# A change to a kernel

A Trainium2 kernel in raw Bass. Each change is traced through the code before it is run; then its result is given, and at the end why.

## The inputs

From the reference program:

~~~python
kernel_name = 'mk_gnn_ffn_d2_gnn_r16_51b405'
~~~

The reference program's inputs, by name, type and shape:

~~~text
x: float32 [6250, 256]
src: int32 [100000]
dst: int32 [100000]
L0_gnn_W1: float32 [256, 256]
L0_gnn_W2: float32 [256, 256]
L0_gnn_b: float32 [256]
L0_ffn_attention_mask: float32 [8, 1, 1, 256]
L0_ffn_wr: float32 [256, 1]
L0_ffn_br: float32 [1]
L0_ffn_w1: float32 [256, 1024]
L0_ffn_b1: float32 [1024]
L0_ffn_w2: float32 [1024, 256]
L0_ffn_b2: float32 [256]
L1_gnn_W: float32 [256, 256]
L1_gnn_att_src: float32 [8, 32]
L1_gnn_att_dst: float32 [8, 32]
L1_gnn_bias: float32 [256]
L1_gnn_W_res: float32 [256, 256]
L1_gnn_ln1_g: float32 [256]
L1_gnn_ln1_b: float32 [256]
L1_gnn_ln2_g: float32 [256]
L1_gnn_ln2_b: float32 [256]
L1_gnn_ffn_w1: float32 [256, 1024]
L1_gnn_ffn_b1: float32 [1024]
L1_gnn_ffn_w2: float32 [1024, 256]
L1_gnn_ffn_b2: float32 [256]
L1_ffn_Wr: float32 [256, 8]
L1_ffn_br: float32 [8]
L1_ffn_W1: float32 [8, 256, 256]
L1_ffn_b1: float32 [8, 256]
L1_ffn_g1: float32 [8, 256]
L1_ffn_be1: float32 [8, 256]
L1_ffn_m1: float32 [8, 256]
L1_ffn_v1: float32 [8, 256]
L1_ffn_W2: float32 [8, 256, 256]
L1_ffn_b2: float32 [8, 256]
L1_ffn_g2: float32 [8, 256]
L1_ffn_be2: float32 [8, 256]
L1_ffn_m2: float32 [8, 256]
L1_ffn_v2: float32 [8, 256]
L1_ffn_Wo: float32 [8, 256, 256]
L1_ffn_bo: float32 [8, 256]
~~~

## The kernel

This version passes the check below. Parts that the changes do not touch are left out, as marked.

~~~python
from collections import namedtuple
from contextlib import ExitStack
import numpy as np
import concourse.bass as bass
from concourse import mybir
F32 = mybir.dt.float32
F32R = mybir.dt.float32r
BF16 = mybir.dt.bfloat16
I32 = mybir.dt.int32
U32 = mybir.dt.uint32
ALU = mybir.AluOpType
ACT = mybir.ActivationFunctionType
AX = mybir.AxisListType
P = 128
N = 6250
NT = 49
NP = NT * P
# ... lines 18 to 22 left out
NW = 66
DEV = 44
NJ = 196
NS = 2 * NJ
Q = 32
# ... lines 28 to 38 left out
RP = 6
RW = 5
RV = 4
RN = 4
# ... lines 43 to 57 left out
RA = 10
# ... lines 59 to 71 left out
    def wait_ge(self, sem, value):
        if self.seen.get(id(sem), 0) < value:
            self.seen[id(sem)] = value
            self.eng.wait_ge(sem, value)
# ... lines 76 to 82 left out
    def done(self, ins):
        self.eng.wait_ge(self.sem, self.mark(ins))
# ... lines 85 to 90 left out
        ins = pe.matmul(ps, lhs(p), rhs(q), start=(first and i == 0), stop=(last and i == 2), skip_group_check=True)
# ... lines 92 to 102 left out
    own.mark(v.scalar_tensor_tensor(out=TA[:, sl], in0=TA[:, sl], scalar=0.25, in1=TA[:, sl],
                                    op0=ALU.mult, op1=ALU.mult))
# ... lines 105 to 114 left out
TW = [tile_windows(t) for t in range(NT)]
def tiles_of(w):
    of = [t for t in range(NT) if w in TW[t]]
    return of[0], of[-1]
def ready_after(w):
    return [t for t in range(NT) if TW[t][-1] == w]
def prep_alloc(nc, sb):
    b = Bag()
    b.DI = sb("DI", [P, 784], I32)
    b.it32 = sb("it32", [P, 512], I32)
    b.iob = sb("iob", [P, P], BF16)
# ... lines 126 to 132 stand in the diff
    b.HIb = sb("HIb", [P, 784], BF16)
    b.DF = sb("DF", [P, 792])
# ... lines 135 to 151 left out
    b.DQ = sb("DQ", [P, 4 * NW])
# ... lines 153 to 172 left out
def prep_sp(nc, c, b, S, A):
    sp = nc.sync
    xv, t0v = nodes(A["x"]), nodes(c.tab0)
    sp.dma_start(c.SRCL[:, :], A["src"]).then_inc(S.src_in, 16)
    for i in (0, 2, 4, 6):
        sp.dma_start(c.X[:, 7 * i:7 * i + 7, :], xv[:, 7 * i:7 * i + 7, :]).then_inc(c.x_in[i], 16)
    sp.dma_start(b.QH[:, :], A["quarters"].partition_broadcast(P)).then_inc(S.dst_in, 16)
    sp.dma_start(b.NH[:, :], A["quarter_rows"]).then_inc(S.dst_in, 16)
    sp.dma_start(b.DROW[:, :], A["dst_rows"]).then_inc(S.rows_in, 16)
    sp.dma_start(b.HBi[:, :], A["row_heads"]).then_inc(S.rows_in, 16)
# ... lines 183 to 188 stand in the diff
        sp.dma_start(t0v[:, 7 * i:7 * i + 7, :], c.ACC[:, 7 * i:7 * i + 7, :]).then_inc(S.tab0_out, 16)
    sp.wait_ge(S.row_rel, 4)
    sp.dma_start(c.relrow, b.DRB[:, :]).then_inc(S.row_out, 16)
    sp.wait_ge(S.wa_lo, 1)
    sp.dma_start(c.wad, b.WA[:, :, :, :].bitcast(F32)).then_inc(S.wa_out, 16)
# ... lines 194 to 199 stand in the diff
    for i in (1, 3, 5):
        a.dma_start(c.X[:, 7 * i:7 * i + 7, :], xv[:, 7 * i:7 * i + 7, :]).then_inc(c.x_in[i], 16)
    a.dma_start(b.DI[:, :], A["dst"]).then_inc(S.dst_in, 16)
    for i in range(7):
        sl = slice(7 * i, 7 * i + 7)
        a.wait_ge(c.x_in[i], 16)
# ... lines 206 to 213 left out
        ins = a.activation(c.ACC[:, k, :], c.X[:, k, :], ACT.Square, bias=b.NM[:, k:k + 1], accum_out=b.SSQ[:, k:k + 1])
# ... lines 215 to 225 left out
    a.wait_ge(S.w_t, 1)
# ... lines 227 to 230 left out
def prep_pool(nc, c, b, S, A):
# ... lines 232 to 239 left out
    po.wait_ge(S.row_num, 2)
    for i in range(4):
        to, of = (x[:, :].rearrange("w (i r) -> w i r", i=3)[:, :, P * i:P * i + P] for x in (b.DRB, b.DRF))
        po.tensor_scalar(to, of, b.HB[:, i:i + 1], None, ALU.subtract).then_inc(S.row_rel, 1)
def prep_pe(nc, c, b, S):
    pe, PB = nc.tensor, c.PB
# ... lines 246 to 251 left out
    pe.wait_ge(S.ident, 1)
    pe.wait_ge(S.w_in, 48)
# ... lines 254 to 256 left out
    ins.then_inc(S.w_t, 1)
    pe.wait_ge(S.w_t_out, 1)
    pe.wait_ge(S.atb, 1)
# ... lines 260 to 263 left out
    ins.then_inc(S.wa_mm, 1)
def prep_dve(nc, c, b, S):
    v, PB = nc.vector, c.PB
# ... lines 267 to 272 stand in the diff
    v.tensor_copy(c.iotaf[:, :], b.it32[:, 0:P])
    v.tensor_copy(c.pidx[:, :], b.it32[:, P:P + 1])
# ... lines 275 to 277 left out
    own.done(v.tensor_copy(b.WB[:, :], b.it32[:, 320:320 + NW]))
    v.tensor_scalar(c.identr[:, :], c.iotaf[:, :], c.pidx[:, 0:1], None, ALU.is_equal).then_inc(S.ident, 1)
# ... lines 280 to 308 left out
    on.wait_ge(S.w_in, 48)
# ... lines 310 to 312 left out
    ins.then_inc(S.atb, 1)
# ... lines 314 to 318 left out
    own.done(v.tensor_scalar(b.RW[:, :], b.it32[:, P:P + 1], Q - 1, None, ALU.bitwise_and))
# ... lines 320 to 322 left out
    heads = b.BQ[:, 0:4 * NW].rearrange("p (w u) -> p w u", u=4)
    v.tensor_tensor(c.REL[:, :].rearrange("p (w i u) -> p w i u", w=NW, u=4),
# ... lines 325 to 338 stand in the diff
def prep(nc, c, A):
# ... lines 340 to 346 stand in the diff
    prep_pe(nc, c, b, S)
    prep_dve(nc, c, b, S)
    nc.all_engine_barrier()
    st.close()
def general_targets(nc, c, b, G, A):
    dst = b.WIN[:, :, :].rearrange("p a b -> p (a b)")[:, 0:NG]
    nc.sync.dma_start(dst.bitcast(I32), A["dst"]).then_inc(G.row, 16)
    nc.vector.wait_ge(G.row, 16)
    nc.vector.tensor_copy(dst, dst.bitcast(I32)).then_inc(G.sum, 1)
    nc.all_engine_barrier()
    nc.gpsimd.sem_clear(G.row)
    nc.gpsimd.sem_clear(G.sum)
    nc.all_engine_barrier()
    return dst
def general_source_pool(po, c, b, G, g, row, table):
    po.tensor_copy(b.IX[:, 0:1], c.SRCL[:, bass.ds(g, 1)]).then_inc(G.sum, 1)
    po.wait_ge(G.sum, 1)
    po.indirect_dma_start(row, None, table, bass.IndirectOffsetOnAxis(ap=b.IX[:, 0:1].bitcast(U32), axis=0)).then_inc(G.row, 16)
# ... lines 365 to 367 left out
    po.sem_clear(G.sum)
def general_first_dve_tile(v, c, b, G, t):
    v.tensor_scalar(b.OR[:, 0, :, :].rearrange("p a n -> p (a n)"), c.iotaf[:, :], b.RL[:, 0:1], None,
                    ALU.is_equal).then_inc(G.onehot, 1)
    v.wait_ge(G.sum, 1)
# ... lines 373 to 399 left out
def pick_views(b):
    flat, at = b.G[:, :, :, :].rearrange("p a b c -> p (a b c)"), 0
    q = Bag()
    def part(n):
# ... lines 404 to 419 left out
    PB = c.PB
# ... lines 421 to 438 left out
    v.tensor_scalar(q.CJ, q.WK, q.NONE, None, ALU.is_ge, ALU.add, accum_out=q.CN).then_inc(S.part, 1)
# ... lines 440 to 473 left out
    PB = c.PB
# ... lines 475 to 480 left out
    own.done(v.scalar_tensor_tensor(out=q.RK, in0=q.RK, scalar=q.NEED, in1=q.EQ, op0=ALU.is_lt, op1=ALU.mult))
    own.done(v.tensor_tensor(q.GT, q.GT, q.RK, ALU.add))
    v.tensor_tensor(c.WSEL[:, :], q.GT, c.WT[:, :], ALU.mult).then_inc(S.selected, 1)
def first_plan(fast, pieces):
# ... lines 485 to 488 left out
    def units():
        waiting = []
        for u in range(NS):
            if u % 2 == 0:
                plan.append(("edges", u // 2))
            n, at = divmod(u - SPLIT0, SPLITS)
# ... lines 495 to 501 left out
                waiting.extend(x for t in ready_after(u // 6) for x in (("shift", t), ("tile", t)))
# ... lines 503 to 576 left out
    return plan if fast else [(step, n) for n in range(NPIECE) for step in SPLIT_STEPS.values()] + plan
# ... lines 578 to 584 left out
        ins = po.tensor_scalar(c.ACC[:, k, :], c.ACC[:, k, :], c.WSEL[:, k:k + 1], None, ALU.mult)
    own.done(ins)
    for k in tiles:
        ins = po.tensor_tensor(c.X[:, k, :], c.X[:, k, :], c.ACC[:, k, :], ALU.add)
# ... lines 589 to 609 left out
        ins = v.tensor_scalar(b.OS[:, i, :], c.iotaf[:, :], c.NODE[:, w:w + 1], float(-P * t), ALU.subtract, ALU.is_equal)
# ... lines 611 to 648 left out
    b.G = sb("G", [P, RU, 2, 257])
    b.OR = sb("OR", [P, RH, 4, Q])
    b.WIN = sb("WIN", [P, RW, 257])
    b.OS = sb("OS", [P, 4, P])
# ... lines 653 to 683 left out
    sp = nc.sync
# ... lines 685 to 689 left out
def first_sp(nc, c, b, S, A, plan, pieces, fast):
    sp = nc.sync
    on = Awaited(sp)
# ... lines 693 to 699 left out
    for step, *x in plan:
        if step == "piece":
            n, = x
            on.wait_ge(S.w_lo, len(pieces))
            if n:
                on.wait_ge(S.piece_out, 32 * n)
# ... lines 706 to 708 left out
            sp.dma_start(dst, src).then_inc(S.piece_in, 16)
        elif step == "piece_out":
            n, = x
            on.wait_ge(S.piece_lo, n + 1)
            sp.dma_start(c.msplit[n][:, 0:512], b.FWs[:, 1, :]).then_inc(S.piece_out, 16)
            sp.dma_start(c.msplit[n][:, 512:1024], b.FWs[:, 0, :]).then_inc(S.piece_out, 16)
        elif not fast:
            continue
        elif step == "edges":
            u, = x
# ... lines 719 to 733 stand in the diff
    for s in range(NS):
        if s >= RU:
            on.wait_ge(S.edge_mm, (s - RU) // 2 + 1)
        for q in range(2):
            po.indirect_dma_start(b.G[:, s % RU, q, 0:256], None, c.tab0, bass.IndirectOffsetOnAxis(
                ap=c.SRCL[:, 2 * s + q:2 * s + q + 1].bitcast(U32), axis=0)).then_inc(pair_in(S, s), 16)
def first_pool_updates(nc, c, S):
    po = nc.gpsimd
    on = Awaited(po)
    on.wait_ge(S.selected, 1)
    own = Own(po, S.pool)
    for g in range(EARLY, BESIDE):
        on.wait_ge(S.taken, half_of(GROUPS[g][-1]) + 1)
# ... lines 747 to 751 left out
def first_pe(nc, c, b, S, plan, pieces, fast):
    pe, PB = nc.tensor, c.PB
    on = Awaited(pe)
    free = {}
    chosen = pick_views(b)
    for step, *x in plan:
        if step == "edges":
            u, = x
            w, first, last = u // 3, u % 3 == 0, u % 3 == 2 or u == NJ - 1
# ... lines 761 to 843 left out
def first_dve(nc, c, b, S, plan, pieces, fast):
    v, PB = nc.vector, c.PB
    on = Awaited(v)
    own = Own(v, S.dve)
    ACC, X = c.ACC, c.X
    chosen, sums = pick_views(b), 0
    def onehot(u):
        if u >= NJ:
            return
        if u >= RH:
            on.wait_ge(S.edge_mm, u - RH + 1)
        one_hots(v, c, b.OR[:, u % RH, :, :], u).then_inc(S.onehot, 1)
    def weights(i):
# ... lines 857 to 859 left out
        v.tensor_tensor(b.FW[1][:, sl], b.FWs[:, i % 2, :], b.FW[0][:, sl].bitcast(F32), ALU.subtract).then_inc(S.w_lo, 1)
# ... lines 861 to 868 left out
    for step, *x in plan:
        if step == "piece_lo":
            n, = x
            on.wait_ge(S.piece_hi, n + 1)
            v.tensor_tensor(b.FWs[:, 0, :].bitcast(F32R), b.FWs[:, 0, :], b.FWs[:, 1, :], ALU.subtract).then_inc(S.piece_lo, 1)
# ... lines 874 to 878 left out
            onehot(u + 2)
        elif step == "shift":
# ... lines 881 to 887 stand in the diff
            f = b.UV[:, k % 2, 1, :]
            if fast:
                on.wait_ge(S.sums, k + 1)
            if k >= 2:
                on.wait_ge(S.uv_t, k - 1)
            own.done(norm(v, f, X[:, k, :], k, c.MEAN, c.RSTD))
            v.tensor_scalar(b.MSK[:, k % 4:k % 4 + 1], b.CNT[:, k:k + 1], 0.0, None, ALU.is_gt)
# ... lines 895 to 898 left out
        elif step == "uv_lo":
# ... lines 900 to 903 left out
            v.tensor_tensor(b.UVr[1][:, :], PB[2][:, :], b.UVr[0][:, :].bitcast(F32), ALU.subtract).then_inc(S.uv_lo, 1)
# ... lines 905 to 958 left out
        elif step == "wsum":
            h, = x
            sums = h + 1
# ... lines 962 to 1014 left out
def first_act(nc, c, b, S, plan):
    a, PB = nc.scalar, c.PB
    on = Awaited(a)
    on.wait_ge(S.consts, 80)
    for step, *x in plan:
# ... lines 1020 to 1060 left out
        elif step == "turn_rows":
# ... lines 1062 to 1066 left out
            a.copy(halved(b.YT[0][:, r, :], n), halved(PB[2][:, :], n)).then_inc(S.rows_hi, 1)
        elif step == "hidden":
# ... lines 1069 to 1076 left out
            if q >= 3:
                on.wait_ge(S.out_mm, q - 2)
            a.copy(b.HT[0][:, q % 3, 0:n], b.TF[:, q % 2, 0:n]).then_inc(S.ht_hi, 1)
def first_layer(nc, c, A):
    st = ExitStack()
    b = first_alloc(nc, lambda n, s, dt=F32: st.enter_context(nc.sbuf_tensor(n, s, dt)))
# ... lines 1083 to 1089 stand in the diff
        if fast:
            first_pool(nc, c, b, S)
        else:
            general_first(nc, c, b, G, A)
        first_pool_updates(nc, c, S)
        first_sp(nc, c, b, S, A, plan, pieces, fast)
        first_pe(nc, c, b, S, plan, pieces, fast)
# ... lines 1097 to 1101 left out
def both_ways(nc, c, body):
    nc.all_engine_barrier()
    flag = nc.values_load_multi_w_load_instructions(c.FLAG[0:1, 0:1], min_val=0, max_val=1,
                                                    skip_runtime_bounds_check_because="0 or 1")[1][0]
# ... lines 1106 to 1148 left out
    sp = nc.sync
# ... lines 1150 to 1152 left out
    for part in range(2):
# ... lines 1154 to 1190 left out
    on = Awaited(po)
    own = Own(po, S.pool)
# ... lines 1193 to 1203 left out
    pe, PB = nc.tensor, c.PB
    on = Awaited(pe)
# ... lines 1206 to 1233 left out
    a, PB = nc.scalar, c.PB
    on = Awaited(a)
# ... lines 1236 to 1270 left out
def attend_dve(nc, c, b, S, plan):
    v, PB = nc.vector, c.PB
    on = Awaited(v)
    own = Own(v, S.dve)
    ACC, X = c.ACC, c.X
# ... lines 1276 to 1327 left out
    own.done(v.scalar_tensor_tensor(out=b.LK[:, :, :], in0=b.AD[:, :, 8:16], scalar=0.2, in1=b.AD[:, :, 8:16],
                                    op0=ALU.mult, op1=ALU.max))
    own.done(v.tensor_tensor(b.ND[:, :, 0:8], b.AD[:, :, 8:16], b.LK[:, :, :], ALU.subtract))
    v.scalar_tensor_tensor(out=b.ND[:, :, 8:16], in0=b.AD[:, :, 8:16], scalar=0.2, in1=b.LK[:, :, :],
                           op0=ALU.mult, op1=ALU.subtract).then_inc(S.nd, 1)
# ... lines 1333 to 1338 left out
    v.tensor_tensor(b.NDS[:, :, 32:48], b.ND[:, :, :], b.NDS[:, :, 16:32], ALU.subtract).then_inc(S.nd_lo, 1)
# ... lines 1340 to 1343 left out
    S = named(nc, c, "att", "dve pool affine_in bias_in zero updated we_in gw_in var std rows z_t z_out z_hi z_lo prod "
                            "bias xd_out h_out a_out res res_out0 res_out1 res_out2 res_out3 tab1_out top top_mm em ns nd nd_exp nd_lo nd_out head_in")
# ... lines 1346 to 1354 left out
    st.close()
def nd_in(S, r):
# ... lines 1357 to 1362 stand in the diff
    return (S.self_in0, S.self_in1, S.self_in2, S.self_in3)[t % 4]
def x_slot(t):
# ... lines 1365 to 1367 left out
def piece_in(S, q):
    return (S.mw_in0, S.mw_in1, S.mw_in2, S.mw_in3, S.mw_in4, S.mw_in5)[q % RQ]
def edge_stream(fast):
# ... lines 1371 to 1377 stand in the diff
        if tok[0] == "add":
            t = tok[1]
            if t + 2 < NT:
                out.append((("fetch_self", t + 2), 0.0))
            if t + 1 < NT:
                out.append((("self", t + 1), 0.4))
            if t == LGROUPS[g][-1]:
# ... lines 1385 to 1391 stand in the diff
    put(("rowhot", 0), 0.0)
    put(("row", RO), 0.0)
    put(("rowhot", 1), 0.0)
    put(("row", RO + 1), 0.0)
    put(("self", 0), 0.0)
    put(("factors", 0), 0.6)
    for i in range(NJ + 1):
        if i == 2:
            put(("constants",), 0.0)
        if i < NJ:
            if i % 3 == 0 and i // 3 + 2 < NW:
                put(("window", i // 3 + 2), 0.0)
            put(("weight", i), 0.4)
            put(("weigh", i), 1.2)
            if i + 2 < NJ:
                put(("onehot", i + 2), 0.2)
# ... lines 1408 to 1438 stand in the diff
    tiles, h = LGROUPS[g], LHALF[g]
    nh = (len(tiles) + 1) // 2
    yield ("fetch_x", g), 0.0, ()
    yield ("shares", g), 0.5, ()
    for i, k in enumerate(tiles):
        yield ("node", g, i, k), 1.4, ()
# ... lines 1445 to 1466 left out
    late = {1: (("xrows_lo", g),), 2: (("logit", g),), 3: (("share", g),), 5: (("bo_add", g, 5),), 6: (("bo_add", g, 6),)}
# ... lines 1468 to 1496 left out
def last_plan(fast):
# ... lines 1498 to 1500 left out
    def behind(late):
        def put(item):
            step, *x = item[0]
            for n, (age, follower) in enumerate(late):
                late[n] = (age + 1, follower)
            due = [n for n, (age, follower) in enumerate(late) if age > 1 or needed_by(step, x, follower)]
            if due:
                plan.extend(follower for age, follower in late[:due[-1] + 1])
                del late[:due[-1] + 1]
            plan.append(item[0])
            late.extend((0, follower) for follower in item[2])
        return put
    for s in range(len(LGROUPS) + 2):
# ... lines 1514 to 1518 left out
        put = (lambda item: plan.append(item[0]), behind(late_nodes), behind(late_experts))
        whole = [sum(c for _, c, _ in x) + 1e-9 for x in lists]
        done, at = [0.0, 0.0, 0.0], [0, 0, 0]
# ... lines 1522 to 1543 left out
    if step in ("turn_rows", "rows"):
        return late[0] == "rows_lo"
    if step == "pause":
        return late[0] in ("rows_lo", "xrows_lo", "share")
    if step == "prepare":
        return late[0] == "xrows_lo" and x[1] >= 2 or late[0] == "logit" and x[1] >= 3
    return step in ("mom2_a", "fetch_x") and late[0] in ("taken", "ht_lo")
def with_weights(plan):
# ... lines 1552 to 1557 left out
    at, early = {}, plan.index(("affine",))
# ... lines 1559 to 1566 left out
    bank, turn = {}, 0
    for step, *x in plan:
        keys = []
        if step in ("turn_rows", "hidden", "layer"):
# ... lines 1571 to 1583 left out
def added_counts():
    n, at = 0, {}
# ... lines 1586 to 1595 left out
def last_alloc(nc, sb):
# ... lines 1597 to 1599 left out
    b.AR = sb("AR", [P, RA, D])
    b.G = sb("G8", [P, RP, 4, 272])
    b.OR2 = sb("OR2", [P, RL, 4, Q])
# ... lines 1603 to 1610 stand in the diff
    b.b2c = sb("b2c", [P, 2])
    b.RI = sb("RI", [P, 2, D])
    b.RD = sb("RD", [P, 4, 8])
# ... lines 1614 to 1639 left out
    b.G = sb("Gg", [P, 2, 272])
    b.WG = sb("WGg", [P, 264])
    b.OR = sb("ORg", [P, P])
    b.WIN = sb("WINg", [P, 4, 264])
    b.E1 = sb("E1g", [P, 16])
# ... lines 1645 to 1649 left out
    own = Own(v, G.step)
# ... lines 1651 to 1675 left out
def general_second(nc, c, G, A):
# ... lines 1677 to 1686 left out
    with nc.Fori(0, NG) as g:
        general_source_pool(nc.gpsimd, c, b, G, g, b.G[:, 0, :], c.tab1)
        own = Own(v, G.step)
# ... lines 1690 to 1700 left out
        with nc.Fori(0, NT) as t:
# ... lines 1702 to 1705 left out
            nc.gpsimd.sem_clear(G.sum)
# ... lines 1707 to 1711 left out
def last_sp(nc, c, b, S, A, plan, fast, out):
    sp = nc.sync
# ... lines 1714 to 1720 stand in the diff
        if step == "constants":
            last_consts_sp(sp, b, S, A)
        elif step == "window":
            w, = x
            if w % 2 == 0:
                first = nc.values_load_multi_w_load_instructions(
                    c.HEAD[0:1, 4 * w:4 * w + 8], engines=[mybir.EngineType.SP], min_val=0, max_val=N - 1,
                    skip_runtime_bounds_check_because="a node's number")[1]
            if w >= RN:
                on.wait_ge(S.nd_mm, last_unit(w - RN) + 1)
            for u in range(4):
                sp.dma_start(b.NDW[:, w % RN, u, :], c.ndt[bass.ds(first[4 * (w % 2) + u], Q), :].rearrange(
                    "n (a c) -> (n a) c", a=3)).then_inc(nd_in(S, w % RN), 16)
        elif step == "row":
            j, = x
            if j >= RO:
# ... lines 1737 to 1748 stand in the diff
                on.wait_ge(S.rows, LHALF_OF[t - RA] + 1)
            sp.dma_start(b.AR[:, t % RA, :], own_rows[:, t, 0:256]).then_inc(slot_in(S, t), 16)
        elif step == "fetch_x":
# ... lines 1752 to 1756 left out
            at = x_slot(t)
            sp.dma_start(b.XR[:, at:at + n, :], xdv[:, t:t + n, :]).then_inc(S.x_in0 if g % 2 == 0 else S.x_in1, 16)
# ... lines 1759 to 1763 left out
        elif step == "weights":
# ... lines 1765 to 1767 left out
            sp.dma_start(b.MW[:, q % RQ, :, :].rearrange("p a n -> p (a n)").bitcast(F32), c.msplit[piece]).then_inc(piece_in(S, q), 16)
        elif step == "store":
# ... lines 1770 to 1772 left out
            at, full = x_slot(t), n - (t + n == NT)
            sp.dma_start(out[P * t:P * (t + full), :].rearrange("(t p) d -> p t d", p=P),
                         b.XR[:, at:at + full, :]).then_inc(stored(S, g), 16)
            if full < n:
                sp.dma_start(out[P * (NT - 1):N, :], b.XR[0:N - P * (NT - 1), at + full, :]).then_inc(S.stored_end, 16)
# ... lines 1778 to 1787 left out
def output_done(on, S, it):
    on.wait_ge(S.out_mm, products_upto(it))
def products_upto(it):
    return sum((len(LGROUPS[i // 8]) + 1) // 2 for i in range(it + 1))
def last_pool(nc, c, b, S):
    po = nc.gpsimd
    on = Awaited(po)
    for j in range(NJ):
        if j >= RP:
            on.wait_ge(S.edge_mm, j - RP + 1)
        for u in range(4):
            po.indirect_dma_start(b.G[:, j % RP, u, :], None, c.tab1, bass.IndirectOffsetOnAxis(
                ap=c.SRCL[:, 4 * j + u:4 * j + u + 1].bitcast(U32), axis=0)).then_inc(g_in(S, j % RP), 16)
def last_pe(nc, c, b, S, plan):
# ... lines 1802 to 1808 stand in the diff
    def weights(it, l):
        q = slot_of[it, l]
        on.wait_ge(piece_in(S, q), 16 * (q // RQ + 1))
        return q % RQ
    for step, *x in plan:
        if step == "sum":
            j, = x
            if j < NJ:
                w, first, last = j // 3, j % 3 == 0, j % 3 == 2 or j == NJ - 1
                on.wait_ge(S.onehot, j + 1)
                on.wait_ge(S.product, j + 1)
                if first and w:
                    on.wait_ge(S.evac, w)
                for u in range(4):
                    ins = pe.matmul(PB[2][Q * u:Q * u + Q, 0:264], b.OR2[:, j % RL, u, :], b.G[:, j % RP, u, 0:264],
                                    start=first, stop=last)
                ins.then_inc(S.edge_mm, 1)
# ... lines 1826 to 1854 stand in the diff
            on.wait_ge(S.rows, h + 1)
            bank(to)
            for kk in range(2):
                for i in range(len(half)):
                    ins = pe.transpose(PB[to][:, 256 * kk + P * i:256 * kk + P * i + P], b.YM[:, i, P * kk:P * kk + P],
                                       c.ident[:, :])
# ... lines 1861 to 1873 left out
        elif step == "output":
            h, m = x
            half, q, w = LHALVES[h], 8 * h + m, 2048 + D * m
            if m == 0:
                if h:
                    on.wait_ge(S.taken, h)
# ... lines 1880 to 1953 left out
        elif step == "products":
# ... lines 1955 to 1965 left out
            ins.then_inc(S.out_mm, 1)
            free[to] = (S.out_add, ADDED[it, h, len(tiles) - 1])
def last_act(nc, c, b, S, plan):
    a, PB = nc.scalar, c.PB
    on = Awaited(a)
    bank_of = rounds_of(plan)
    for step, *x in plan:
# ... lines 1973 to 1978 left out
            on.wait_ge(S.affine, 1)
        elif step == "evac":
# ... lines 1981 to 1988 stand in the diff
            on.wait_ge(S.var, g + 1)
            a.activation(c.TMPC[:, sl], c.TMPA[:, sl], ACT.Sqrt).then_inc(S.std, 1)
        elif step == "mom2_b":
            g, = x
            sl = slice(LGROUPS[g][0], LGROUPS[g][-1] + 1)
            on.wait_ge(S.xvar, g + 1)
            a.activation(c.TMPC[:, sl], c.TMPA[:, sl], ACT.Sqrt).then_inc(S.xstd, 1)
        elif step == "turn_rows":
# ... lines 1997 to 2009 left out
            a.copy(halved(b.YT[0][:, r, :], n), halved(b.TY[:, :], n)).then_inc(S.rows_hi, 1)
# ... lines 2011 to 2036 left out
        elif step == "logit":
            g, = x
            L = len(LGROUPS[g])
# ... lines 2040 to 2062 left out
def last_dve_consts(v, on, own, c, b, S):
# ... lines 2064 to 2072 left out
        ins = v.tensor_tensor(b.BIA[:, l, :], b_, be_, ALU.add)
# ... lines 2074 to 2080 left out
    own.done(v.scalar_tensor_tensor(out=b.BO3[:, :], in0=high, scalar=b.bom[:, 0:1], in1=low, op0=ALU.mult, op1=ALU.add))
    wr = b.WRs[:, :].rearrange("p (k n) -> p k n", k=2)
    own.done(v.tensor_copy(b.WRr[:, :, 0, :], wr))
    v.tensor_tensor(b.WRr[:, :, 1, :], wr, b.WRr[:, :, 0, :].bitcast(F32), ALU.subtract).then_inc(S.router, 1)
def last_dve(nc, c, b, S, plan, fast):
    v, PB = nc.vector, c.PB
    on = Awaited(v)
    own = Own(v, S.dve)
    AR, XR = b.AR, b.XR
    bank_of = rounds_of(plan)
    def rowhot(j):
        on.wait_ge(row_in(S, j), 16 * (j // RO + 1))
        if j >= 2:
            on.wait_ge(S.nd_mm, j - 1)
        v.tensor_scalar(b.OT[:, j % 2, :], b.ROW[:, j % RO, :], c.pmod[0:3 * Q, 0:1], None,
                        ALU.is_equal).then_inc(S.rowhot, 1)
    for step, *x in plan:
        if step == "affine":
            last_dve_consts(v, on, own, c, b, S)
        elif step == "rowhot":
            rowhot(*x)
        elif step == "weight":
# ... lines 2103 to 2110 stand in the diff
        elif step == "weigh":
            j, = x
            on.wait_ge(own.sem, weights_done)
            row = b.G[:, j % RP, :, 0:256].rearrange("p u (h d) -> p u h d", h=8)
            v.tensor_tensor(row, row, b.G[:, j % RP, :, 256:264].unsqueeze(3).to_broadcast([P, 4, 8, 32]),
                            ALU.mult).then_inc(S.product, 1)
        elif step == "onehot":
            j, = x
            if j >= RL:
                on.wait_ge(S.edge_mm, j - RL + 1)
            one_hots(v, c, b.OR2[:, j % RL, :, :], j).then_inc(S.onehot, 1)
        elif step == "self":
            t, = x
# ... lines 2124 to 2142 stand in the diff
            if fast:
                on.wait_ge(S.sums, t[-1] + 1)
# ... lines 2145 to 2162 left out
        elif step in ("mom_a", "mom2_a"):
            g, = x
            moments_a(v, on, c, own, stats_done, own.sem, slice(LGROUPS[g][0], LGROUPS[g][-1] + 1), c.MEAN)
        elif step in ("mom_b", "mom2_b"):
            g, = x
            moments_b(v, on, c, own, slice(LGROUPS[g][0], LGROUPS[g][-1] + 1)).then_inc(S.var if step == "mom_b" else S.xvar, 1)
        elif step in ("mom_c", "mom2_c"):
# ... lines 2170 to 2232 left out
        elif step == "logit":
            g, = x
            L = len(LGROUPS[g])
            lg = b.LG[:, 0:L, :]
            on.wait_ge(S.logit_mm, g + 1)
            sums = PB[bank_of["prepare", g, 2]][:, 0:16 * L].rearrange("p (i e) -> p i e", e=16)
# ... lines 2239 to 2272 left out
        elif step == "h_lo":
# ... lines 2274 to 2278 left out
            v.tensor_tensor(b.H[l][1][:, m, 0:n], b.TM[:, m, 0:n], b.H[l][0][:, m, 0:n].bitcast(F32),
                            ALU.subtract).then_inc(S.h2_lo if l else S.h1_lo, 1)
        elif step == "out_add":
            it, h = x
            g, e = divmod(it, 8)
            for i, k in enumerate(LGROUPS[g][2 * h:2 * h + 2]):
                on.wait_ge(S.out_mm, products_upto(it) - (len(LGROUPS[g]) > 2 and h == 0))
# ... lines 2286 to 2293 left out
def last_consts_sp(sp, b, S, A):
# ... lines 2295 to 2300 left out
    sp.dma_start(b.brr[:, :], A["L1_ffn_br"].partition_broadcast(P)).then_inc(S.consts, 16)
    for i in range(3):
# ... lines 2303 to 2309 stand in the diff
                             "mw_in0 mw_in1 mw_in2 mw_in3 mw_in4 mw_in5 h1_mm h2_mm h1_relu h2_relu h1_hi h2_hi h1_lo "
                             "h2_lo out_mm out_add shared stored0 stored1 stored2 stored_end")
    G = named(nc, c, "lastg", "row onehot sum step own out")
    def body(fast):
        plan = last_plan(fast)
        if not fast:
# ... lines 2316 to 2338 left out
def program(nc, A, out):
# ... lines 2340 to 2343 left out
    top, rows, late = ExitStack(), ExitStack(), ExitStack()
    def space(stack, side="left"):
        return lambda n, s, dt=F32: stack.enter_context(nc.sbuf_tensor(n, s, dt, side=side))
    sb = space(top, "right")
    c.identr = sb("identr", [P, P], F32R)
    c.ident = c.identr[:, :].bitcast(F32)
# ... lines 2350 to 2357 left out
    c.FLAG = sb("FLAG", [1, 2], I32)
# ... lines 2359 to 2365 left out
    c.PB = [ctx.enter_context(nc.psum_tensor(f"PB{i}", [P, 512], F32)) for i in range(8)]
    c.tab0 = nc.dram_tensor("tab0", (NP, 256), F32, kind="Internal").ap()
    c.tab1 = nc.dram_tensor("tab1", (NP, 272), F32, kind="Internal").ap()
    c.ndt = nc.dram_tensor("ndt", (NP + P, 48), BF16, kind="Internal").ap()
    c.relrow = nc.dram_tensor("relrow", (NW, WU), BF16, kind="Internal").ap()
# ... lines 2371 to 2377 stand in the diff
    c.X = space(rows)("X", [P, NT, D])
    c.ACC = space(rows)("ACC", [P, NT, D])
    prep(nc, c, A)
    c.WT = space(late)("WT", [P, NT])
    first_layer(nc, c, A)
    late.close()
    give_back(nc, c)
    c.GW = [space(top, "right")("GWh", [P, 4096], F32R), space(top, "right")("GWl", [P, 4096], F32R)]
    c.DEN = space(top, "right")("DEN", [P, NT, 8])
    c.HEAD = space(top, "right")("HEAD", [1, 4 * NW + 1], I32)
# ... lines 2388 to 2410 left out
def layout(inputs):
# ... lines 2412 to 2414 left out
    first = first_edges()
# ... lines 2416 to 2438 left out
~~~

## The check

Each version is built for the chip and then run in the instruction-level simulator with its race detector on. The run must end, and the outputs must be finite and agree with the reference within bounds. A version can fail by a data race, a semaphore race, a deadlock, NaN or inf, wrong values, a read of memory that it has not written, or a refusal by the build. The simulator fills memory that was never written with NaN and refuses most reads of bytes that still belong to an earlier tile.

## Change 1, to the kernel above

~~~diff
--- before.py
+++ after.py
@@ -126,7 +126,10 @@
     b.IOK = sb("IOK", [P, P, KB], BF16)
     b.WB = sb("WB", [P, NW])
     b.DV = sb("DV", [P, NW])
-    b.FL = sb("FL", [P, 2])
+    b.FL = sb("FL", [P, 5])
+    b.D1 = sb("D1", [P, 4 * NW - 3])
+    b.D2 = sb("D2", [P, NW - 1, 2])
+    b.ZERO = sb("ZERO", [P, 264])
     b.LOi = sb("LOi", [P, 784], I32)
     b.HIi = sb("HIi", [P, 784], I32)
     b.LOb = sb("LOb", [P, 784], BF16)
@@ -183,6 +186,11 @@
     sp.dma_start(b.WW[:, :, :], A["L1_gnn_W"].rearrange("(k p) n -> p k n", p=P)).then_inc(S.w_in, 16)
     sp.dma_start(b.ATC[:, :, :], A["attc"]).then_inc(S.w_in, 16)
     sp.dma_start(b.HM[:, :, :], A["headmask"]).then_inc(S.w_in, 16)
+    sp.wait_ge(S.zeros, 1)
+    sp.wait_ge(c.x_in[6], 16)
+    for part in c.part:
+        sp.dma_start(part.rearrange("(p k) n -> p k n", p=P), b.ZERO[:, :].unsqueeze(1).to_broadcast(
+            [P, (NP + P) // P, 264])).then_inc(S.zero_out, 16)
     for i in range(7):
         sp.wait_ge(S.table, i + 1)
         sp.wait_ge(S.table_a, i + 1)
@@ -194,6 +202,7 @@
     sp.wait_ge(S.tab0_out, 112)
     sp.wait_ge(S.row_out, 16)
     sp.wait_ge(S.wa_out, 16)
+    sp.wait_ge(S.zero_out, 32)
 def prep_act(nc, c, b, S, A):
     a = nc.scalar
     xv = nodes(A["x"])
@@ -267,6 +276,7 @@
     on = Awaited(v)
     own = Own(v, S.dve)
     v.memset(b.EPS[:, :], 1e-5).then_inc(S.eps, 1)
+    v.memset(b.ZERO[:, :], 0.0).then_inc(S.zeros, 1)
     on.wait_ge(S.iota, 1)
     own.done(v.tensor_copy(b.iob[:, :], b.it32[:, 0:P]))
     v.tensor_copy(b.IOK[:, :, :], b.iob[:, :].unsqueeze(2).to_broadcast([P, P, KB]))
@@ -325,14 +335,19 @@
                     b.DF[:, :].rearrange("p (w i u) -> p w i u", w=NW, u=4),
                     heads.unsqueeze(2).to_broadcast([P, NW, 3, 4]), ALU.subtract)
     v.tensor_tensor(b.DQ[:, :], b.BQ[:, 1:4 * NW + 1], b.BQ[:, 0:4 * NW], ALU.subtract)
+    v.tensor_tensor(b.D2[:, :, :], heads[:, 0:NW - 1, 2:4], heads[:, 0:NW - 1, 0:2], ALU.subtract)
     own.done(v.tensor_tensor(b.DV[:, :], heads[:, :, 0], b.WB[:, :], ALU.subtract))
     own.done(v.scalar_tensor_tensor(out=b.DV[:, :], in0=b.DV[:, :], scalar=-1.0, in1=b.DV[:, :], op0=ALU.mult, op1=ALU.max))
-    v.tensor_scalar(b.DQ[:, :], b.DQ[:, :], float(Q - 1) + 0.5, None, ALU.is_gt)
+    v.tensor_scalar(b.D1[:, :], b.DQ[:, 0:4 * NW - 3], 0.5, None, ALU.is_lt)
+    v.tensor_scalar(b.D2[:, :, :], b.D2[:, :, :], float(Q) - 0.5, None, ALU.is_lt)
     own.done(v.tensor_scalar(b.DV[:, :], b.DV[:, :], float(DEV) + 0.5, None, ALU.is_gt))
+    own.done(v.tensor_scalar(b.DQ[:, :], b.DQ[:, :], float(Q - 1) + 0.5, None, ALU.is_gt))
     v.tensor_reduce(b.FL[:, 0:1], b.DV[:, :], AX.X, ALU.max)
-    own.done(v.tensor_reduce(b.FL[:, 1:2], b.DQ[:, :], AX.X, ALU.max))
-    own.done(v.tensor_tensor(b.FL[:, 0:1], b.FL[:, 0:1], b.FL[:, 1:2], ALU.max))
-    own.done(v.tensor_copy(c.FLAG[0:1, 0:1], b.FL[0:1, 0:1]))
+    v.tensor_reduce(b.FL[:, 1:2], b.D1[:, :], AX.X, ALU.max)
+    v.tensor_reduce(b.FL[:, 2:3], b.D2[:, :, :].rearrange("p w u -> p (w u)"), AX.X, ALU.max)
+    own.done(v.tensor_reduce(b.FL[:, 3:4], b.DQ[:, :], AX.X, ALU.max))
+    own.done(v.tensor_reduce(b.FL[:, 4:5], b.FL[:, 0:4], AX.X, ALU.max))
+    own.done(v.tensor_copy(c.FLAG[0:1, 0:1], b.FL[0:1, 4:5]))
     on.wait_ge(S.wa, 1)
     own.done(v.tensor_copy(b.WA[:, 0, :, :], b.WAf[:, :, :]))
     v.tensor_tensor(b.WA[:, 1, :, :], b.WAf[:, :, :], b.WA[:, 0, :, :].bitcast(F32), ALU.subtract).then_inc(S.wa_lo, 1)
@@ -340,7 +355,7 @@
     st = ExitStack()
     b = prep_alloc(nc, lambda n, s, dt=F32: st.enter_context(nc.sbuf_tensor(n, s, dt)))
     S = named(nc, c, "prep", "dve iota eps src_in dst_in ol hist deg degroot summed mean squares std scale table table_a tab0_out "
-                           "w_in ident w_t w_t_out atb wa_mm wa wa_lo wa_out rows_in row_num row_rel row_out")
+                           "w_in ident w_t w_t_out atb wa_mm wa wa_lo wa_out rows_in row_num row_rel row_out zeros zero_out")
     prep_sp(nc, c, b, S, A)
     prep_act(nc, c, b, S, A)
     prep_pool(nc, c, b, S, A)
@@ -719,15 +734,7 @@
             for i in (2 * u, 2 * u + 1):
                 if i < len(pieces):
                     fetch(i)
-        elif step == "shift":
-            t, = x
-            n = len(TW[t])
-            on.wait_ge(S.shift, t + 1)
-            sp.dma_start(c.osd[t][:, 0:P * n], b.OS[:, 0:n, :].rearrange("p a n -> p (a n)")).then_inc(S.shift_out, 16)
     on.wait_ge(S.piece_out, 32 * NPIECE)
-    if not fast:
-        return
-    on.wait_ge(S.shift_out, 16 * NT)
 def first_pool(nc, c, b, S):
     po = nc.gpsimd
     on = Awaited(po)
@@ -881,7 +888,6 @@
             t, = x
             if t:
                 on.wait_ge(S.tile_mm, t)
-                on.wait_ge(S.shift_out, 16 * t)
             tile_shifts(v, c, b, t).then_inc(S.shift, 1)
         elif step == "inputs":
             k, = x
@@ -1083,7 +1089,7 @@
     pieces = first_pieces(A)
     S = named(nc, c, "l1", "dve consts w_in0 w_in1 w_lo pair_in0 pair_in1 pair_in2 pair_in3 pair_in4 pair_in5 pair_in6 edge_mm onehot evac shift tile_mm sums uv uv_t uv_hi uv_lo "
                            "uv_mm et emb ssq length var std rows rows_t rows_hi rows_lo wsum hid gelu ht_hi ht_lo "
-                           "out_mm taken part total shift_out piece_in piece_hi piece_lo piece_out selected pool xvar xstd")
+                           "out_mm taken part total piece_in piece_hi piece_lo piece_out selected pool xvar xstd")
     G = named(nc, c, "l1g", "row onehot sum")
     def body(fast):
         plan = first_plan(fast, len(pieces))
@@ -1357,6 +1363,12 @@
     return (S.nd_in0, S.nd_in1, S.nd_in2, S.nd_in3)[r]
 def row_in(S, j):
     return (S.row_in0, S.row_in1)[j % RO]
+def quarters_of(w):
+    return 4 if w < NW - 1 else 2
+def placed_upto(w):
+    return 16 * sum(quarters_of(i) for i in range(w + 1))
+def sum_in(S, t):
+    return (S.sum_in0, S.sum_in1)[t % 2]
 def last_unit(w):
     return min(3 * w + 2, NJ - 1)
 def slot_in(S, t):
@@ -1371,7 +1383,7 @@
     out, parts, g = [], [], 0
     if not fast:
         return [[(("fetch_self", t), 0.1) for t in tiles] for tiles in LGROUPS]
-    waiting, done_window = [], []
+    waiting, coming = [], []
     def put(tok, cost):
         nonlocal out, g
         out.append((tok, cost))
@@ -1385,7 +1397,7 @@
                 parts.append(out)
                 out, g = [], g + 1
     for tok in (("row", 0), ("window", 0), ("row", 1), ("window", 1), ("fetch_self", 0),
-                ("shift", 0), ("fetch_self", 1), ("residual", 0), ("residual", 1)):
+                ("fetch_self", 1), ("residual", 0), ("residual", 1)):
         put(tok, 0.0)
     for j in range(2):
         put(("onehot", j), 0.0)
@@ -1408,31 +1420,29 @@
                 put(("rowhot", i + 2), 0.5)
                 if i + 2 + RO < NJ:
                     put(("row", i + 2 + RO), 0.0)
-        late = waiting[:1]
-        for t in late:
-            put(("tile", t), 1.3)
-            if t + 1 < NT:
-                put(("shift", t + 1), 0.0)
+        for t in coming:
+            put(("add", t), 1.0)
+        coming = waiting[:1]
+        for t in coming:
+            put(("fetch_sums", t), 0.0)
         del waiting[:1]
+        if i + 1 < NJ:
+            put(("factors", i + 1), 0.0)
         if i:
-            put(("sum", i - 1), 1.2)
+            put(("sum", i - 1), 1.8)
             if i % 3 == 0 or i == NJ:
                 w = (i - 1) // 3
                 put(("evac", w), 0.3)
-                done_window = [w]
+                put(("place", w), 0.0)
                 waiting.extend(ready_after(w))
-        for t in late:
-            put(("add", t), 0.6)
-        if i + 1 < NJ:
-            put(("factors", i + 1), 0.6)
-        for w in done_window:
-            put(("evac_lo", w), 0.5)
-        done_window = []
-    for t in waiting:
-        put(("tile", t), 1.3)
-        if t + 1 < NT:
-            put(("shift", t + 1), 0.0)
-        put(("add", t), 0.6)
+    for t in coming:
+        put(("add", t), 1.0)
+    for n, t in enumerate(waiting):
+        if n == 0:
+            put(("fetch_sums", t), 0.0)
+        if n + 1 < len(waiting):
+            put(("fetch_sums", waiting[n + 1]), 0.0)
+        put(("add", t), 1.0)
     parts[-1].extend(out)
     return parts
 def node_stream(g):
@@ -1603,8 +1613,8 @@
     b.OT = sb("OT", [3 * Q, 2, 512], BF16)
     b.ROW = sb("ROW", [3 * Q, RO, 512], BF16)
     b.NDW = sb("NDW", [3 * Q, RN, 4, 16], BF16)
-    b.WIN = [sb("WIN2h", [P, RV, 264], F32R), sb("WIN2l", [P, RV, 264], F32R)]
-    b.OS = sb("OS2", [P, 4, P], F32R)
+    b.WIN = sb("WIN2", [P, RV, 264])
+    b.SUMS = [sb("SUMa", [P, 2, 264]), sb("SUMb", [P, 2, 264])]
     b.E1 = sb("E1", [P, 4, 16])
     b.fb1 = sb("gb1", [P, 8])
     b.g2c = sb("g2c", [P, 2])
@@ -1714,7 +1724,7 @@
     on = Awaited(sp)
     rdv, xdv = nodes(c.resd), nodes(c.xd)
     own_rows = nodes(c.tab1) if fast else nodes(c.accd)
-    first = []
+    first, heads = [], []
     slots = [key for step, *x in plan if step == "weights" for q, piece, key in [x]]
     on.wait_ge(c.nd_out, 32)
     for step, *x in plan:
@@ -1737,12 +1747,25 @@
                 on.wait_ge(S.rowhot, j - RO + 1)
             sp.dma_start(b.ROW[:, j % RO, :], c.relrow[j // 3, 512 * (j % 3):512 * (j % 3) + 512].partition_broadcast(3 * Q)).then_inc(
                 row_in(S, j), 16)
-        elif step == "shift":
+        elif step == "place":
+            w, = x
+            if w % 2 == 0:
+                heads = nc.values_load_multi_w_load_instructions(
+                    c.HEAD[0:1, 4 * w:4 * w + 8], engines=[mybir.EngineType.SP], min_val=0, max_val=N - 1,
+                    skip_runtime_bounds_check_because="a node's number")[1]
+            on.wait_ge(S.evac, w + 1)
+            if w:
+                on.wait_ge(S.placed, placed_upto(w - 1))
+            for u in range(quarters_of(w)):
+                sp.dma_start(c.part[u % 2][bass.ds(heads[4 * (w % 2) + u], Q), :], b.WIN[Q * u:Q * u + Q, w % RV, :]).then_inc(
+                    S.placed, 16)
+        elif step == "fetch_sums":
             t, = x
-            n = len(TW[t])
-            if t:
-                on.wait_ge(S.tile_mm, t)
-            sp.dma_start(b.OS[:, 0:n, :].rearrange("p a n -> p (a n)").bitcast(F32), c.osd[t][:, 0:P * n]).then_inc(S.shift, 16)
+            on.wait_ge(S.placed, placed_upto(TW[t][-1]))
+            if t >= 2:
+                on.wait_ge(S.sums, t - 1)
+            for i in range(2):
+                sp.dma_start(b.SUMS[i][:, t % 2, :], c.part[i][P * t:P * t + P, :]).then_inc(sum_in(S, t), 16)
         elif step == "fetch_self":
             t, = x
             if t >= RA:
@@ -1802,7 +1825,6 @@
     pe, PB = nc.tensor, c.PB
     on = Awaited(pe)
     free, bank_of, slot_of = {}, rounds_of(plan), piece_slots(plan)
-    tiles_done, factors = 0, 0
     def bank(i):
         if i in free:
             on.wait_ge(*free[i])
@@ -1826,29 +1848,14 @@
         elif step == "factors":
             i, = x
             on.wait_ge(S.rowhot, i + 1)
-            if i:
-                on.wait_ge(S.factor, i)
-            if tiles_done:
-                on.wait_ge(S.sums, tiles_done)
-            w = i // 3
+            if i >= 2:
+                on.wait_ge(S.factor, i - 1)
+            w, at = i // 3, 64 * (i % 2)
             on.wait_ge(nd_in(S, w % RN), 64 * (w // RN + 1))
             for u in range(4):
-                ins = pe.matmul(PB[1][:, 16 * u:16 * u + 16], b.OT[:, i % 2, P * u:P * u + P], b.NDW[:, w % RN, u, :],
+                ins = pe.matmul(PB[1][:, at + 16 * u:at + 16 * u + 16], b.OT[:, i % 2, P * u:P * u + P], b.NDW[:, w % RN, u, :],
                                 start=True, stop=True)
             ins.then_inc(S.nd_mm, 1)
-            factors = i + 1
-        elif step == "tile":
-            t, = x
-            on.wait_ge(S.shift, 16 * (t + 1))
-            on.wait_ge(S.evac, TW[t][-1] + 1)
-            on.wait_ge(S.factor, factors)
-            if t:
-                on.wait_ge(S.sums, t)
-            for i, w in enumerate(TW[t]):
-                pe.matmul(PB[1][:, 0:264], b.OS[:, i, :], b.WIN[0][:, w % RV, :], start=(i == 0), stop=False)
-                ins = pe.matmul(PB[1][:, 0:264], b.OS[:, i, :], b.WIN[1][:, w % RV, :], start=False, stop=(w == TW[t][-1]))
-            ins.then_inc(S.tile_mm, 1)
-            tiles_done = t + 1
         elif step == "turn_rows":
             h, = x
             half, to = LHALVES[h], bank_of[step, h]
@@ -1981,8 +1988,8 @@
             w, = x
             on.wait_ge(S.edge_mm, min(3 * w + 3, NJ))
             if w >= RV:
-                on.wait_ge(S.tile_mm, tiles_of(w - RV)[1] + 1)
-            a.copy(b.WIN[0][:, w % RV, :], PB[2][:, 0:264]).then_inc(S.win_hi, 1)
+                on.wait_ge(S.placed, placed_upto(w - RV))
+            a.copy(b.WIN[:, w % RV, :], PB[2][:, 0:264]).then_inc(S.evac, 1)
         elif step == "mom_b":
             g, = x
             sl = slice(LGROUPS[g][0], LGROUPS[g][-1] + 1)
@@ -2103,8 +2110,8 @@
             j, = x
             on.wait_ge(g_in(S, j % RP), 64 * (j // RP + 1))
             on.wait_ge(S.nd_mm, j + 1)
-            v.tensor_tensor(b.E1[:, :, :], b.G[:, j % RP, :, 256:272], PB[1][:, 0:64].rearrange("p (u c) -> p u c", u=4),
-                            ALU.mult).then_inc(S.factor, 1)
+            factors = PB[1][:, 64 * (j % 2):64 * (j % 2) + 64].rearrange("p (u c) -> p u c", u=4)
+            v.tensor_tensor(b.E1[:, :, :], b.G[:, j % RP, :, 256:272], factors, ALU.mult).then_inc(S.factor, 1)
             on.wait_ge(S.factor, j + 1)
             own.mark(v.tensor_tensor(b.G[:, j % RP, :, 256:264], b.E1[:, :, 0:8], b.E1[:, :, 8:16], ALU.max))
             weights_done = own.n
@@ -2124,19 +2131,14 @@
             hk = AR[:, t % RA, :].rearrange("p (h d) -> p h d", h=8)
             on.wait_ge(slot_in(S, t), 16 * (t // 4 + 1))
             v.tensor_tensor(hk, hk, c.DEN[:, t, :].unsqueeze(2).to_broadcast([P, 8, 32]), ALU.mult).then_inc(S.weighed_self, 1)
-        elif step == "evac_lo":
-            w, = x
-            on.wait_ge(S.win_hi, w + 1)
-            if w >= RV:
-                on.wait_ge(S.tile_mm, tiles_of(w - RV)[1] + 1)
-            v.tensor_tensor(b.WIN[1][:, w % RV, :], PB[2][:, 0:264], b.WIN[0][:, w % RV, :].bitcast(F32),
-                            ALU.subtract).then_inc(S.evac, 1)
         elif step == "add":
             t, = x
-            on.wait_ge(S.tile_mm, t + 1)
+            one, two = (part[:, t % 2, :] for part in b.SUMS)
+            on.wait_ge(sum_in(S, t), 32 * (t // 2 + 1))
+            own.done(v.tensor_tensor(one, one, two, ALU.add))
             on.wait_ge(S.weighed_self, t + 1)
-            v.tensor_tensor(AR[:, t % RA, :], AR[:, t % RA, :], PB[1][:, 0:256], ALU.add)
-            v.tensor_tensor(c.DEN[:, t, :], c.DEN[:, t, :], PB[1][:, 256:264], ALU.add).then_inc(S.sums, 1)
+            v.tensor_tensor(AR[:, t % RA, :], AR[:, t % RA, :], one[:, 0:256], ALU.add)
+            v.tensor_tensor(c.DEN[:, t, :], c.DEN[:, t, :], one[:, 256:264], ALU.add).then_inc(S.sums, 1)
         elif step == "shares":
             g, = x
             t = LGROUPS[g]
@@ -2303,7 +2305,7 @@
         sp.dma_start(b.TM[8 * i:8 * i + 8, 0, 0:D], A["L1_ffn_bo"]).then_inc(S.consts, 16)
 def last_layers(nc, c, A, out):
     S = named(nc, c, "last", "dve consts g_in0 g_in1 g_in2 g_in3 g_in4 g_in5 nd_in0 nd_in1 nd_in2 nd_in3 row_in0 row_in1 rowhot onehot "
-                             "nd_mm factor product edge_mm win_hi evac shift tile_mm sums self_in0 self_in1 self_in2 self_in3 "
+                             "nd_mm factor product edge_mm evac placed sum_in0 sum_in1 sums self_in0 self_in1 self_in2 self_in3 "
                              "weighed_self x_in0 x_in1 res_in0 res_in1 res_add var std rows rows_t rows_out rows_hi rows_lo "
                              "hid gelu ht_hi ht_lo out_ffn taken xvar xstd bn_var bn_std affine router xrows xrows_t "
                              "xrows_hi xrows_lo logit_mm logit centred expd share share_t share_out bo_mm bo_add "
@@ -2371,7 +2373,7 @@
     c.resd = nc.dram_tensor("resd", (NP, D), F32, kind="Internal").ap()
     c.xd = nc.dram_tensor("xd", (NP, D), F32, kind="Internal").ap()
     c.accd = nc.dram_tensor("accd", (NP, D), F32, kind="Internal").ap()
-    c.osd = nc.dram_tensor("osd", (NT, P, 512), F32, kind="Internal").ap()
+    c.part = [nc.dram_tensor(f"part{i}", (NP + P, 264), F32, kind="Internal").ap() for i in range(2)]
     c.wad = nc.dram_tensor("wad", (P, 2, 2, 16), F32, kind="Internal").ap()
     c.msplit = nc.dram_tensor("msplit", (NPIECE, P, 1024), F32, kind="Internal").ap()
     c.x_in = [ctx.enter_context(nc.semaphore(f"x_in{i}")) for i in range(7)]
~~~

### Trace

1. The diff, hunk by hunk.
 - Prep alloc: FL grows to 5 columns; D1 [P,261], D2 [P,65,2] and ZERO [P,264] are added.
 - Prep SP: waits on zeros and x_in[6], then two DMAs fill c.part; a closing wait on zero_out 32.
 - Prep DVE: memset of ZERO; two more comparisons feed FLAG.
 - First layer: the osd store and the shift_out waits go.
 - Helpers quarters_of, placed_upto and sum_in are added.
 - Edge stream: tile, shift and evac_lo go; place and fetch_sums come; factors moves before sum.
 - Last alloc: one F32 WIN, two SUMS of two slots; OS2 goes.
 - Last SP: place and fetch_sums DMAs.
 - Last PE: factors alternate between columns 0:64 and 64:128 of PB[1], with a looser S.factor wait; tile goes.
 - Last ACT: evac copies PB[2] to WIN and increments S.evac.
 - Last DVE: weight reads the alternating half; add reads SUMS.
 - Names and DRAM: placed, sum_in0, sum_in1; c.part replaces c.osd.

2. Is c.part written before it is read? `v.memset(b.ZERO[:, :], 0.0).then_inc(S.zeros, 1)` precedes `sp.wait_ge(S.zeros, 1)`. Each part has NP+P = 6400 rows, and `(p k)` gives 128 x 50, matching the broadcast of 50. Two DMAs raise zero_out to 32, SP waits for it, and `nc.all_engine_barrier()` follows. Every row holds zeros before the last phase.

3. Flags. DQ is read by D1 before it is overwritten in place, with an awaited DV instruction between. D1 covers 0:261, the differences up to head 261; window 65 uses heads 260 and 261. D2 covers windows 0 to 64. The reduces write FL 0:4, the last is awaited, FL 4 is awaited, then FLAG is copied. DVE is strict FIFO, so waiting on a later instruction covers the earlier ones. No hazard is visible here.

4. First layer without osd. SP has no branch for "shift" and skips it. DVE still waits `S.tile_mm, t` before rewriting OS. The general path now falls through to the same piece_out wait it had already. Any other use of shift_out would be in unseen lines.

5. Do the place DMAs overwrite good rows? Quarters 0 and 2 share part 0, 1 and 3 share part 1. Inside a window D2 sends any distance below 32 to the general path, so the simultaneous writes are disjoint. Across windows, place w waits `S.placed, placed_upto(w - 1)`, so writes go in order. A later block could put zeros over an earlier one only from its head on; strictly rising heads (D1) keep the earlier same-part quarter's real rows below that head, assuming sorted targets, as the dst layout in unseen lines must give. Highest row: 6249 + 32 = 6281, below 6400. HEAD at w = 64 reads 256:264 of 265.

6. Counts. placed_upto(0) = 64, placed_upto(64) = 4160, placed_upto(65) = 4192. Each wait is for the whole total issued so far or an earlier total, and place w starts only after w-1 landed, so no partial increments can satisfy it. ACT evac at w = RV = 4 waits for 64, which frees WIN slot 0. sum_in: two DMAs of 16 per tile, so tile 0 needs 32 and tile 2 needs 64 on sum_in0. Fetch 2 waits S.sums >= 1, add 0. These agree.

7. Deadlock? SP, PE, ACT and DVE walk one plan. Place w follows evac w; fetch_sums t follows the place of TW[t][-1]; add t comes an iteration later. In the tail, fetch waiting[n+1] precedes add waiting[n], and its S.sums wait names the tile before that, already added. No backward wait appears.

8. PB[2]. Evac is now read by ACT only, after edge_mm; PE's next window waits `S.evac, w`, and ACT raises it on the copy itself. The DVE read of PB[2] is gone. WIN is written whole by ACT before place reads it after S.evac w+1.

9. PB[1]. PE writes `PB[1][:, at + 16 * u:...]` with at = 64*(i%2). The previous code waited `S.factor, i`, meaning weight i-1 had read its factors. The new wait is `S.factor, i - 1` for i >= 2, meaning only weight i-2 has. Both halves sit in bytes 0 to 511 of one 2 KiB bank, all 128 partitions. By columns the halves are disjoint, but the Trainium skill's PSUM page says TensorE writing and VectorE reading one bank and quadrant at once is a collision even at disjoint columns, and that the hardware neither arbitrates nor stalls.

10. Can another wait keep factors i away from the read in weight i-1? Trip i = 1: PE needs rowhot >= 2 and nd_in; there is no factor wait. Both rowhot 0 and rowhot 1 are put in the prologue. DVE's weight 0 waits nd_mm >= 1, factors 0. With g_in landed, DVE reads PB[1] 0:64 while PE may write 64:128 for factors 1.

11. Middle trip, i = 61. Factors 61 is put in iteration 60, after weight 60. PE waits rowhot >= 62; rowhot 61 is put in iteration 59, and so on DVE precedes weight 60. It waits factor >= 60, weight 59. PE's preceding sum is sum 58, put in iteration 59, needing product >= 59, weigh 58. None of these requires weight 60. In the other direction weight 60 waits nd_mm >= 61, which is factors 60. So factors 61 and the read of weight 60 are unordered.

12. Last trip, i = 195: factor >= 194, rowhot >= 196 and sum 192 do not of themselves cover weight 194. Interleaved node and expert steps could separate some pairs in time, but nothing makes them do so for all 195. PE is released by rowhot and factor just as DVE approaches the next weight, so overlap is easily met.

13. start=True clears has_written for the whole bank in the quadrants that the matmul writes, here all 128 partitions. Each factor matmul is a single group that overwrites, and the data of the other half stays, so values alone would survive this.

14. Add. `one` is summed in place and awaited before being read; AR is guarded by weighed_self; S.sums rides on the final read. SUMS slots are refilled only after that.

15. Weighing. Placement, zeroing and semaphore totals hold in the printed lines. The one fault found is the relaxed wait on the shared bank PB[1]: the TensorE write of factors i beside the VectorE read in weight i-1, first possible at i = 1 and recurring throughout. The remaining uncertainty is whether the check's detector counts disjoint columns of one bank. The forecast is a PSUM bank conflict.

Verdict before the run: it fails with a data race (chance of passing: 29 in 100).

### Result

The version failed with a data race.

~~~text
PsumBankConflict: PSUM bank conflict (core 0): DVE READ(PB1) and the earlier PE WRITE(PB1) both use PSUM bank 1, partitions 0-31, and nothing orders them: the earlier instruction is PE instruction #5704 and engine DVE is only synchronized with PE instructions through #5700.
Prior Instruction I-32695 :  PE Matmult out=[dt.float32@PB1_set+112:[[512, 128], [1, 16]]] in=[dt.bfloat16@NDW_set+48:[[256, 96], [1, 16]], dt.bfloat16@OT_set+896:[[1024, 96], [1, 128]]] start_tensor_calc=True stop_tensor_calc=True tile_size=(128, 128) tile_position=(0, 0)  update:S[last_nd_mm]++1
Current Instruction I-48920 : DVE TensorTensor wait:S[last_nd_mm]>=1 out=[dt.float32@E1_set:[[64, 128], [1, 64]]] in=[dt.float32@G8_set+256:[[6528, 128], [272, 4], [1, 16]], dt.float32@PB1_set:[[512, 128], [1, 64]]] op=AluOpType.mult  update:S[last_factor]++1
~~~

## Trying a fix

Steps 9 and 10 found it. PE #5704 is the fourth matmul of factors 1 (`PB1_set+112` is 64 + 48). DVE's instruction is weight 0, whose `last_nd_mm` >= 1 covers PE only through #5700, factors 0. Each factors i must wait for weight i-1, as `S.factor` >= i supplies; the column halves may stay.

~~~diff
--- before.py
+++ after.py
@@ -1849,6 +1849,6 @@
             i, = x
             on.wait_ge(S.rowhot, i + 1)
-            if i >= 2:
-                on.wait_ge(S.factor, i - 1)
+            if i:
+                on.wait_ge(S.factor, i)
             w, at = i // 3, 64 * (i % 2)
             on.wait_ge(nd_in(S, w % RN), 64 * (w // RN + 1))
~~~

Factors i now starts after weight i-1 has read PB[1], and weight i still waits for factors i through `nd_mm`, so the bank's accesses alternate. No deadlock follows: weight i precedes factors i+1 in the plan and needs only factors i. No count or space changes. The run stopped at the first weight, so a fault in the later place, fetch_sums or add steps could still show; their printed counts agree, which favours a pass. Chance of passing: 83 in 100.

The patched version passed the check.

The run confirms that the restored wait cures the fault in the simulator; the patched version was not run on a chip. It gives up the overlap of factors i with the read in weight i-1, so the code still alternates between the two column halves but no longer needs to. "must wait" is too strong: halves in different banks would need no such wait. "needs only factors i" is false: weight i also waits `on.wait_ge(g_in(S, j % RP), 64 * (j // RP + 1))`.

## Why change 1 failed

The deciding rule is in the Trainium skill's PSUM page and the message: ordering goes by bank and 32-partition quadrant, so disjoint columns do not help. Before the change `on.wait_ge(S.factor, i)` kept each new write behind the previous weight's read.

On a chip the page has a TensorE write against a VectorE access raise PSUM_COLLISION and colliding reads return wrong data. This version's overlap there is not run.

The trace in hindsight. Steps 9 to 12 decided it.

Step 5 is false where it says "Highest row: 6249 + 32 = 6281": the 32 rows from 6249 end at row 6280, and 6281 is the exclusive end. The bound of 6400 still holds.

The result settles step 15's doubt: the detector does count disjoint columns of one bank. Step 5 assumed sorted targets from unseen lines, and step 4 left other uses of shift_out open. The patched version keeps the placement, zeroing and FLAG code, so those were no obstacle to the check.

To carry over. When a PSUM tile is double-buffered by columns and its wait is loosened by one, check whether both halves share a 2 KiB bank and quadrant. If they do, a wait must still order the TensorE write and the other engine's read of the other half, in one direction or the other. The same holds for any accesses by two of TensorE, VectorE and ScalarE to one bank and quadrant.
